# A change to a kernel

A Trainium2 kernel in raw Bass for eight cores. Each change is traced through the code before it is run; then its result is given, and at the end why.

## The kernel

This version passes the check below. Parts that the changes do not touch are left out, as marked.

~~~python
import math
import contextlib
import numpy as np
import ml_dtypes
import concourse.bass as bass
import concourse.mybir as mybir
F32 = mybir.dt.float32
BF16 = mybir.dt.bfloat16
I32 = mybir.dt.int32
AF = mybir.ActivationFunctionType
ALU = mybir.AluOpType
AX = mybir.AxisListType
D = 1024
DC = 32
DHR = 32
H = 8
DK = 128
E = 8
FF = 2048
EPS = 1e-5
# ... lines 21 to 26 stand in the diff
SEM_NAMES = (["qc", "qk", "qwo", "qkk", "qz", "x0", "x1", "x2", "x3", "sc", "xs", "o0", "o1", "o2",
              "xr0", "xr1", "xr2", "xr3", "g0", "g1", "y0", "y1", "y2", "y3"]
             + ["w%d" % i for i in range(NW)]
# ... lines 30 to 37 stand in the diff
RKPOS = A5POS + 5
def gate_steps(n):
    out = []
    if n < 3 * GLEN:
        for nm, o in GPOS.items():
# ... lines 43 to 90 left out
        for ft in range(16):
# ... lines 92 to 106 left out
def build_nc(T):
    NT = T // 128
# ... lines 109 to 115 left out
    dx = nc.dram_tensor("x", [T, D], F32, kind="ExternalInput").ap()
    dy = nc.dram_tensor("y", [T, D], F32, kind="ExternalOutput").ap()
    dw = {}
    for nm, shp in [("wdq", [D, DC]), ("wdkv", [D, DC]), ("wkr", [D, DHR]),
                    ("wuq", [DC, H * DK]), ("wuk", [DC, H * DK]), ("wuv", [DC, H * DK]),
                    ("wqr", [DC, H * DHR]), ("wo_attn", [H * DK, D]),
                    ("rw", [E, D]), ("wg", [E, D, FF]), ("wp", [E, D, FF]), ("wexp", [E, FF, D]),
                    ("bdq", [DC]), ("bdkv", [DC]), ("bkr", [DHR]),
                    ("buq", [H * DK]), ("buk", [H * DK]), ("buv", [H * DK]),
# ... lines 125 to 151 stand in the diff
        ]:
            S[nm] = en(nc.sbuf_tensor("s_" + nm, shp, dt)).ap()
        pb = en(nc.psum_tensor("psum8", [128, 4096], F32)).ap()
        pbf = pb.bitcast(BF16)
        m = {s: en(nc.semaphore("sem_" + s)) for s in SEM_NAMES}
        block = en(nc.Block())
        ring = S["ring"]
        xn = S["moe"].rearrange("p (i d) -> p i d", i=NT)
        hT = S["moe"][:, 0:16 * CAP].rearrange("p (f t) -> p f t", f=16)
        xsb = S["moe"][:, 16 * CAP:16 * CAP + 5 * D].rearrange("p (j d) -> p j d", j=5)
        WO = ring[:, 8:10, :].rearrange("p a (c d) -> p (a c) d", d=D)
        xin = ring[:, 10:12, :].rearrange("p a b -> p (a b)").bitcast(F32).rearrange("p (s d) -> p s d", s=4)
# ... lines 164 to 175 stand in the diff
        lav = S["la"].rearrange("p (i e) -> p i e", e=8)
        gexv = S["gex"].rearrange("p (i e) -> p i e", e=8)
        laT = S["la"].rearrange("p (i e) -> p e i", e=8)
        gexT = S["gex"].rearrange("p (i e) -> p e i", e=8)
        gs = S["gs"]
        cs = S["cs"]
# ... lines 182 to 187 stand in the diff
            return pbf[:, b * 1024: b * 1024 + w]
        def slot(k):
            return pb[:, k * 1024:(k + 1) * 1024]
        @block.sync
        def _(q):
            for nm in ("eyeb", "eyef", "onesf", "onesb", "ltri", "ec"):
                q.dma_start(out=S[nm], in_=dw[nm]).then_inc(m["qc"], 16)
            for dst, src in [(S["bcat"][0:32, :], "bdkv"), (S["bcat"][32:64, :], "bkr"), (S["bcat"][64:96, :], "bdq")]:
                q.dma_start(out=dst, in_=dw[src].rearrange("(p o) -> p o", o=1),
                            allow_slow_non_contiguous=True).then_inc(m["qc"], 16)
            for dst, src, w in [(S["rbB"], "rb", 8), (S["bkvB"], "bdkv", 32), (S["tmpB"][:, 0:1], "temp", 1)]:
                q.dma_start(out=dst, in_=dw[src].rearrange("(o d) -> o d", o=1).broadcast_to([128, w]),
                            allow_slow_non_contiguous=True).then_inc(m["qc"], 16)
            for i in range(NT):
# ... lines 202 to 212 stand in the diff
                r0 = e * CAP
                q.dma_start(out=xsb[:, 0:4, :], in_=dxs[r0:r0 + 512, :].rearrange("(j p) d -> p j d", p=128)
                            ).then_inc(m["xs"], 16)
                q.dma_start(out=xsb[0:32, 4, :], in_=dxs[r0 + 512:r0 + CAP, :]).then_inc(m["xs"], 16)
            q.wait_ge(m["sc"], 2 * NT * 16)
# ... lines 218 to 232 left out
            for i in range(NT):
                if i == 0:
                    q.wait_ge(m["t_o"], 5 * E)
                if i >= 4:
                    q.wait_ge(m["v_y"], i - 3)
                    q.dma_start(out=dy[(i - 4) * 128:(i - 3) * 128, :], in_=xb[:, i % 4, :]).then_inc(
                        m["y%d" % (i % 4)], 16)
                    q.wait_ge(m["y%d" % (i % 4)], 16 * (i // 4))
                q.dma_start(out=xb[:, i % 4, :], in_=dx[i * 128:(i + 1) * 128, :]).then_inc(m["xr%d" % (i % 4)], 16)
            for i in range(NT - 4, NT):
                q.wait_ge(m["v_y"], i + 1)
# ... lines 244 to 255 stand in the diff
                (S["wcat"][:, :, 0:32], dw["wdkv"].rearrange(cp, p=128)),
                (S["wcat"][:, :, 32:64], dw["wkr"].rearrange(cp, p=128)),
                (S["wcat"][:, :, 64:96], dw["wdq"].rearrange(cp, p=128)),
                (S["wcat"][:, :, 104:136], dw["wdkv"].rearrange(cp, p=128)),
            ]:
                g.dma_start(out=dst, in_=src).then_inc(m["qk"], 16)
            g.dma_start(out=WO, in_=dw["wo_attn"].rearrange("(c p) d -> p c d", p=128)).then_inc(m["qwo"], 16)
# ... lines 263 to 281 left out
            g.wait_ge(m["x3"], 16 * (NT // 4))
            for i in range(8):
                load_w(0, i)
            g.wait_ge(m["t_wp"], 2)
            load_w(0, 8)
            load_w(0, 9)
# ... lines 288 to 299 stand in the diff
            for s in range(3):
                g.wait_ge(m["o%d" % s], 16 * len(range(s, 5 * E, 3)))
            for i in range(NT):
                if i >= 2:
# ... lines 304 to 318 stand in the diff
            for h in range(H):
# ... lines 320 to 333 stand in the diff
                xk = xbk[B % 2]
                t.wait_ge(m["v_tr"], 4 * B + 4)
                if B >= 1:
                    t.wait_ge(m["s_pj"], B)
                for c in range(8):
                    mm = t.matmul(pb[0:96, 2 * 512:3 * 512], S["wcat"][:, c, 0:96], xk[:, c, :],
                                  start=(c == 0), stop=(c == 7))
                mm.then_inc(m["t_pj"], 1)
# ... lines 342 to 345 left out
                for j in range(4):
                    for c in range(8):
                        mm = t.matmul(pb[:, 3 * 512 + 40 * j:3 * 512 + 40 * (j + 1)], xk[:, c, j * 128:(j + 1) * 128],
                                      S["wcat"][:, c, 96:136], start=(c == 0), stop=(c == 7))
                mm.then_inc(m["t_tm"], 1)
            for i in range(NT):
# ... lines 352 to 354 left out
                for c in range(8):
                    mm = t.transpose(bankb(i % 2)[:, c * 128:(c + 1) * 128], xn[:, i, c * 128:(c + 1) * 128], S["eyeb"])
# ... lines 357 to 359 left out
                if i == 10:
                    t.wait_ge(m["qwo"], 16)
                    t.wait_ge(m["v_pre"], 6)
                    for gg in range(2):
                        for dh in range(2):
                            for h4 in range(4):
                                h = 4 * gg + h4
                                mm = t.matmul(pb[32 * h4:32 * h4 + 32, (4 + 2 * gg + dh) * 512:(5 + 2 * gg + dh) * 512],
# ... lines 368 to 487 left out
            def x_tile(e, j):
# ... lines 489 to 492 left out
                for c in range(8):
                    mm = t.transpose(bankb(2 * k)[:, c * 128:c * 128 + r], xsb[0:r, j, c * 128:(c + 1) * 128],
# ... lines 495 to 498 left out
            for e in range(E):
                for ft in range(16):
                    if ft == 0:
                        t.wait_ge(m["v_x"], 5 * (e + 1))
                    for i, nm, sem in ((0, "G", "t_g"), (1, "P", "t_p")):
# ... lines 504 to 507 left out
                        wt = ring[:, wi, :].rearrange("p (c f) -> p c f", c=8)
                        for c in range(8):
                            for th in range(2):
                                mm = t.matmul(bank(2 * k + th, HC), wt[:, c, (ft % 4) * 128:(ft % 4 + 1) * 128],
                                              S["xT"][:, c, th * HC:(th + 1) * HC], start=(c == 0), stop=(c == 7))
                        mm.then_inc(m[sem], 1)
                for j in range(5):
                    k = mtake(("O", e, j))
                    r = 128 if j < 4 else 32
                    for f in range(16):
# ... lines 518 to 521 left out
                        wt = ring[:, 8 + f // 4, :].rearrange("p (f d) -> p f d", f=4)
                        for dh in range(2):
                            mm = t.matmul(pb[0:r, (2 * k + dh) * 512:(2 * k + dh + 1) * 512],
                                          hT[:, f, j * 128:j * 128 + r], wt[:, f % 4, dh * 512:(dh + 1) * 512],
                                          start=(f == 0), stop=(f == 15))
                        if j == 4 and f % 4 == 3 and f < 15:
                            mm.then_inc(m["t_wf"], 1)
                    mm.then_inc(m["t_o"], 1)
# ... lines 530 to 539 stand in the diff
                          ).then_inc(m["v_pre"], 1)
            v.wait_ge(m["t_pre"], 2)
# ... lines 542 to 551 stand in the diff
            v.wait_ge(m["v_t"], 1)
            v.reciprocal(tp[:, 2:3], tp[:, 1:2]).then_inc(m["v_t"], 1)
            v.wait_ge(m["v_t"], 2)
            v.tensor_scalar(S["rbB"], S["rbB"], tp[:, 2:3], None, ALU.mult).then_inc(m["v_t"], 1)
# ... lines 556 to 566 left out
                v.scalar_tensor_tensor(S["nmr"][:, i:i + 1], S["mv"][:, i, 0:1], -1.0, S["rsd"][:, i, 0:1],
                                       ALU.mult, ALU.mult).then_inc(m["v_nm"], 1)
                v.tensor_scalar_add(S["rsd"][:, i, 1:2], S["rsd"][:, i, 0:1], 1.0).then_inc(m["v_nm"], 1)
# ... lines 570 to 582 left out
                v.tensor_tensor(S["ckt"][:, 4 * B:4 * B + 4, :], src[:, :, 8:40],
                                S["bkvB"].unsqueeze(1).broadcast_to([128, 4, 32]), ALU.add).then_inc(m["v_tm"], 1)
# ... lines 585 to 597 left out
                        v.tensor_copy(S["wpr"][:, gg, :], slot(2 + gg)).then_inc(m["v_pre"], 1)
# ... lines 599 to 601 left out
                        v.tensor_tensor(S["c0"][:, dh * 512:(dh + 1) * 512], pb[0:1, (4 + dh) * 512:(5 + dh) * 512],
                                        borow[:, dh * 512:(dh + 1) * 512], ALU.add).then_inc(m["v_pre"], 1)
# ... lines 604 to 609 left out
            def top2():
# ... lines 611 to 648 left out
                done(v.tensor_copy(S["cnt"], cs[:, 3, :]))
                done(v.reciprocal(gs[:, :, 2:3], gs[:, :, 1:2]))
                after()
                for k, mx in ((0, 3), (1, 5)):
                    ins = v.tensor_tensor(S["w12"][:, k, :], gs[:, :, mx:mx + 1].squeeze(2),
# ... lines 654 to 657 left out
            def slots_of(k):
                o = k * 1024
                v.wait_ge(m["t_gt"], 10)
                rk = pb[:, o:o + 128].rearrange("p (i e) -> p i e", e=8)
                v.tensor_tensor(gk, rk, S["ec"][:, 1:2, :].broadcast_to([128, NT, 8]), ALU.add).then_inc(m["v_g"], 1)
                v.tensor_scalar(gexv, rk, float(CAP), 1e6, ALU.is_ge, ALU.mult).then_inc(m["v_g"], 1)
                v.tensor_copy(S["rk"], pb[:, o:o + 128]).then_inc(m["v_t"], 1)
                v.reduce_max(gs[0:1, 0, 7:8], pb[0:1, o + 512:o + 520], axis=AX.X).then_inc(m["v_t"], 1)
                v.wait_ge(m["v_g"], 32)
                v.tensor_tensor(gk, gk, gexv, ALU.max).then_inc(m["v_g"], 1)
                v.wait_ge(m["v_g"], 33)
                v.tensor_tensor(gexv, oh1, gk, ALU.mult).then_inc(m["v_g"], 1)
                v.tensor_tensor(lav, oh2, gk, ALU.mult).then_inc(m["v_g"], 1)
                v.wait_ge(m["v_g"], 35)
                v.reduce_sum(gs[:, :, 0:1], gexv, axis=AX.X).then_inc(m["v_g"], 1)
# ... lines 673 to 680 stand in the diff
            def finish_unit(u):
                qb, gg = u // 2, u % 2
                v.wait_ge(m["t_pv"], 16 * (u + 1))
                if u >= 1:
                    v.wait_ge(m["v_un"], u)
                v.tensor_copy(S["ucp"], bank(6)).then_inc(m["v_uz"], 1)
                v.tensor_copy(S["zcp"], bank(7)).then_inc(m["v_uz"], 1)
                v.wait_ge(m["v_uz"], 2 * u + 2)
                v.reciprocal(S["rz"], S["zcp"]).then_inc(m["v_rz"], 1)
                v.reduce_max(S["zst"][:, u:u + 1], S["zcp"], axis=AX.X)
# ... lines 691 to 697 stand in the diff
                v.wait_ge(m["p_r"], i + 1)
                v.wait_ge(m["g%d" % (i % 2)], 32 * (i // 2 + 1))
                xt = xb[:, i % 4, :]
                v.scalar_tensor_tensor(xt, gb[:, i % 2, 0, :], S["w12"][:, 0, i:i + 1], xt, ALU.mult, ALU.add
                                       ).then_inc(m["v_cb"], 1)
                v.wait_ge(m["v_cb"], 2 * i + 1)
                v.scalar_tensor_tensor(xt, gb[:, i % 2, 1, :], S["w12"][:, 1, i:i + 1], xt, ALU.mult, ALU.add
                                       ).then_inc(m["v_cb"], 1)
                v.wait_ge(m["v_cb"], 2 * i + 2)
                v.wait_ge(m["t_y"], i + 1)
                v.tensor_tensor(xt, xt, slot(k), ALU.add).then_inc(m["v_y"], 1)
# ... lines 709 to 733 left out
                                v.tensor_scalar(cs[0:8, 1, :], S["eyef"][0:8, 0:8], gs[0:8, 0, 3:4], None, ALU.mult
                                                ).then_inc(m["v_g"], 1)
# ... lines 736 to 759 left out
            for e in range(E):
# ... lines 761 to 763 left out
                for ft in range(16):
                    k = POS_M[("P", e, ft)] % 4
                    n = 16 * e + ft
                    v.wait_ge(m["s_relu"], n + 1)
                    v.wait_ge(m["t_p"], n + 1)
                    v.tensor_tensor(hT[:, ft, :].rearrange("p (a b) -> p a b", a=2),
                                    S["rl"][:, n % 2, :].rearrange("p (a b) -> p a b", a=2),
                                    slot(k).rearrange("p (a b) -> p a b", a=2)[:, :, 0:HC], ALU.mult
                                    ).then_inc(m["v_h"], 1)
                if e + 1 < E:
# ... lines 774 to 781 stand in the diff
                if i == 0:
                    s.wait_ge(m["v_pre"], 1)
                s.wait_ge(m["v_st"], 3 * i + 3)
                s.activation(out=S["rsd"][:, i, 1:2], in_=S["mv"][:, i, 1:2], func=AF.Sqrt, bias=S["epsc"]
                             ).then_inc(m["s_sd"], 1)
            def evac_pj(B):
                s.wait_ge(m["t_pj"], B + 1)
                s.activation(out=S["P96"][0:96, B * 512:(B + 1) * 512], in_=pb[0:96, 2 * 512:3 * 512],
                             func=AF.Identity, bias=S["bcat"]).then_inc(m["s_pj"], 1)
            s.wait_ge(m["qc"], 12 * 16)
            sqrt(0)
            for i in range(NT):
                if i + 1 < NT:
                    sqrt(i + 1)
                s.wait_ge(m["v_nm"], 3 * i + 2)
                s.activation(out=xn[:, i, :], in_=xin[:, i % 4, :], func=AF.Identity, bias=S["nmr"][:, i:i + 1],
                             scale=S["rsd"][:, i, 0:1]).then_inc(m["s_xn"], 1)
# ... lines 799 to 834 left out
            for e in range(E):
                for ft in range(16):
# ... lines 837 to 841 left out
                    s.activation(out=S["rl"][:, n % 2, :].rearrange("p (a b) -> p a b", a=2),
                                 in_=slot(k).rearrange("p (a b) -> p a b", a=2)[:, :, 0:HC], func=AF.Relu
                                 ).then_inc(m["s_relu"], 1)
                for j in range(5):
                    k = POS_M[("O", e, j)] % 4
                    n = 5 * e + j
                    r = 128 if j < 4 else 32
                    s.wait_ge(m["t_o"], n + 1)
                    if n >= 3:
# ... lines 851 to 856 stand in the diff
    r = 128 if j < 4 else 32
    v.wait_ge(m["t_x"], 5 * e + j + 1)
    v.tensor_copy(S["xT"][:, :, j * 128:j * 128 + r], bankb(2 * k).rearrange("p (c t) -> p c t", c=8)[:, :, 0:r]
                  ).then_inc(m["v_x"], 1)
def make_in_map(x_core, inputs):
    f32 = np.float32
    mm = {"x": np.ascontiguousarray(np.asarray(x_core, f32))}
    key = {
# ... lines 865 to 869 left out
        "wg": "L0_ffn_wg", "wp": "L0_ffn_wp", "wexp": "L0_ffn_wo",
    }
    for k, src in key.items():
        mm[k] = np.ascontiguousarray(np.asarray(inputs[src], f32))
    mm["eyeb"] = np.eye(128, dtype=BF)
    mm["eyef"] = np.eye(128, dtype=f32)
# ... lines 876 to 883 stand in the diff
    x = np.asarray(inputs["L0_attn_h_t"], np.float32)
    B, T, _ = x.shape
    nc = build_nc(T)
    in_maps = [make_in_map(x[b], inputs) for b in range(B)]
    res = run_bass_kernel_spmd(nc, in_maps, core_ids=list(range(B)))
    return np.stack([np.asarray(r["y"], np.float32) for r in res.results], axis=0)
~~~

## The check

Each version is built for the chip and then run in the instruction-level simulator with its race detector on. The run must end, and the outputs must be finite and agree with the reference within bounds. A version can fail by a data race, a semaphore race, a deadlock, NaN or inf, wrong values, a read of memory that it has not written, or a refusal by the build. The simulator fills memory that was never written with NaN and refuses most reads of bytes that still belong to an earlier tile.

## Change 1, to the kernel above

~~~diff
--- before.py
+++ after.py
@@ -21,6 +21,8 @@
 SC = 1.0 / math.sqrt(DK + DHR)
 CAP = 544
 HC = CAP // 2
+REG = 2048
+ZMAX = 1e25
 ROWS = E * CAP
 NW = 12
 BF = ml_dtypes.bfloat16
@@ -30,8 +32,11 @@
              + ["t_pre", "t_tr", "t_pj", "t_tm", "t_q", "t_s", "t_pv", "t_uz", "t_gt", "t_wp",
                 "t_x", "t_g", "t_p", "t_o", "t_wf", "t_y",
                 "v_pre", "v_st", "v_nm", "v_tr", "v_tm", "v_q", "v_uz", "v_rz", "v_un", "v_g", "v_t",
-                "v_h", "v_x", "v_cb", "v_y",
-                "s_sd", "s_xn", "s_pj", "s_ex", "s_g", "s_relu", "s_ov", "p_r"])
+                "v_h", "v_x", "v_cb", "v_y", "v_zf", "v_fl", "v_fl2", "t_zf",
+                "s_sd", "s_xn", "s_pj", "s_ex", "s_g", "s_relu", "s_ov", "p_r"]
+             + ["r_z", "r_x", "r_xn", "r_sc", "r_sl", "r_xs", "r_w", "r_wo", "r_tx", "r_vx", "r_tg", "r_tp", "r_sr", "r_vh",
+                "r_to", "r_so", "r_st", "r_tq", "r_vq", "r_ts", "r_vm", "r_se", "r_te", "r_ve", "r_tu", "r_vz",
+                "r_vu", "r_tn", "r_vn", "r_ty", "r_g", "r_pr", "r_vc", "r_vy", "r_y"])
 GPOS = {"A1": 0, "A2": 1, "P1": 2, "P2": 3, "A3": 4, "P3": 5, "A4": 6}
 GLEN = 7
 A5POS = 3 * GLEN
@@ -125,27 +130,29 @@
                     ("bqr", [H * DHR]), ("bo", [D]), ("rb", [E]), ("temp", [1])]:
         dw[nm] = nc.dram_tensor(nm, shp, F32, kind="ExternalInput").ap()
     for nm, shp, dt in [("eyeb", [128, 128], BF16), ("eyef", [128, 128], F32), ("onesf", [128, 128], F32),
-                        ("onesb", [128, 128], BF16), ("ltri", [128, 128], BF16), ("ec", [128, 2, 8], F32)]:
+                        ("onesb", [128, 128], BF16), ("ltri", [128, 128], BF16), ("ec", [128, 3, 8], F32)]:
         dw[nm] = nc.dram_tensor(nm, shp, dt, kind="ExternalInput").ap()
-    dxs = nc.dram_tensor("xs_rows", [ROWS + 1, D], BF16, kind="Internal").ap()
-    dor = nc.dram_tensor("out_rows", [ROWS + 1, D], F32, kind="Internal").ap()
+    dxs = nc.dram_tensor("xs_rows", [ROWS, D], BF16, kind="Internal").ap()
+    dxs2 = nc.dram_tensor("xs_all", [E * REG, D], BF16, kind="Internal").ap()
+    dor2 = nc.dram_tensor("out_all", [E * REG, D], F32, kind="Internal").ap()
+    dor = nc.dram_tensor("out_rows", [ROWS, D], F32, kind="Internal").ap()
     with contextlib.ExitStack() as stack:
         en = stack.enter_context
         S = {}
         for nm, shp, dt in [
             ("eyeb", [128, 128], BF16), ("eyef", [128, 128], F32), ("onesf", [128, 128], F32),
-            ("onesb", [128, 128], BF16), ("ltri", [128, 128], BF16), ("ec", [128, 2, 8], F32),
+            ("onesb", [128, 128], BF16), ("ltri", [128, 128], BF16), ("ec", [128, 3, 8], F32),
             ("wcat", [128, 8, 136], BF16), ("bcat", [96, 1], F32),
             ("rbB", [128, 8], F32), ("bkvB", [128, 32], F32), ("tmpB", [128, 4], F32), ("epsc", [128, 1], F32),
             ("P96", [128, T], BF16), ("kk2", [128, T], BF16), ("ckt", [128, NT, 32], BF16),
-            ("Gt", [128, 8, 64], BF16), ("wpr", [128, 2, D], BF16), ("c0", [1, D], BF16),
+            ("Gt", [128, 8, 64], BF16), ("gcst", [128, 8], BF16), ("wpr", [128, 2, D], BF16), ("c0", [1, D], BF16),
             ("qt", [128, 2, 2, 512], BF16), ("Eb", [128, 6, 1024], BF16),
             ("ucp", [128, 512], F32), ("zcp", [128, 512], F32), ("rz", [128, 512], F32),
             ("un", [128, 2, T], BF16), ("zst", [128, 16], F32),
             ("bst", [128, 4, 12], F32), ("mv", [128, NT, 2], F32), ("rsd", [128, NT, 2], F32), ("nmr", [128, NT], F32),
             ("la", [128, 128], F32), ("gex", [128, 128], F32), ("gs", [128, 16, 8], F32), ("cs", [128, 4, 8], F32),
             ("oh1", [128, 128], F32), ("oh2", [128, 128], F32), ("gk", [128, 128], F32), ("selb", [128, 128], BF16), ("rk", [128, 128], F32),
-            ("sl", [128, 2, NT], I32), ("w12", [128, 2, NT], F32), ("cnt", [128, 8], BF16), ("fl", [1, 4], I32),
+            ("sl", [128, 4, NT], I32), ("w12", [128, 2, NT], F32), ("cnt", [128, 8], BF16), ("fl", [1, 4], I32),
             ("xT", [128, 8, CAP], BF16), ("ost", [128, 3, D], F32),
             ("moe", [128, 16 * D], BF16), ("ring", [128, NW, 4096], BF16),
             ("rl", [128, 2, CAP], BF16),
@@ -164,12 +171,12 @@
         xbk = [S["xT"][:, :, 0:512], S["Eb"].rearrange("p a b -> p (a b)")[:, 0:4096].rearrange(
             "p (c t) -> p c t", c=8)]
         pre = S["ost"].rearrange("p a b -> p (a b)").bitcast(BF16)
-        wuqe, wuk, wuv, rw8 = pre[0:33, 0:1024], pre[0:32, 1024:2048], pre[0:32, 2048:3072], pre[0:8, 3072:4096]
+        wuqe, wuke, wuv, rw8 = pre[0:33, 0:1024], pre[0:33, 1024:2048], pre[0:32, 2048:3072], pre[0:8, 3072:4096]
         wuqT = pre[:, 4096:4096 + 8 * 34].rearrange("p (h c) -> p h c", h=8)
-        wukT = pre[:, 4400:4400 + 256].rearrange("p (h c) -> p h c", h=8)
-        wuvT = pre[:, 4656:4656 + 256].rearrange("p (h c) -> p h c", h=8)
-        buvT = pre[:, 4912:4920]
-        buv8 = pre[0:8, 4928:5056]
+        wukT = pre[:, 4400:4400 + 272].rearrange("p (h c) -> p h c", h=8)
+        wuvT = pre[:, 4672:4672 + 256].rearrange("p (h c) -> p h c", h=8)
+        buvT = pre[:, 4928:4936]
+        buv8 = pre[0:8, 4944:5072]
         borow = pre[0:1, 5120:6144]
         xb = ring[:, 0:2, :].rearrange("p a b -> p (a b)").bitcast(F32).rearrange("p (s d) -> p s d", s=4)
         gb = ring[:, 2:4, :].rearrange("p a b -> p (a b)").bitcast(F32).rearrange("p (s k d) -> p s k d", s=2, k=2)
@@ -182,6 +189,18 @@
         oh1 = S["oh1"].rearrange("p (i e) -> p i e", e=8)
         oh2 = S["oh2"].rearrange("p (i e) -> p i e", e=8)
         gk = S["gk"].rearrange("p (i e) -> p i e", e=8)
+        rgx = ring[:, 0, :].bitcast(F32).rearrange("p (s d) -> p s d", s=2)
+        rxn = ring[:, 1, 0:D]
+        rwc = ring[:, 2:8, :]
+        rsl = ring[:, 1, 2 * D:2 * D + 128].bitcast(I32)[:, 0:2 * NT].rearrange("p (k i) -> p k i", k=2)
+        rxs = ring[:, 8, :].rearrange("p (j d) -> p j d", j=4)
+        rzr = ring[:, 1, D:2 * D]
+        rrl = ring[:, 1, 3 * D:3 * D + 512]
+        rqs, rcs = ring[:, 9, 0:128], ring[:, 9, 128:256]
+        rE, rET = ring[:, 10, 0:T], ring[:, 10, T:2 * T].rearrange("p (k q) -> p k q", k=NT)
+        rst = ring[:, 9, 256:272].bitcast(F32)
+        run = ring[:, 9, 512:768]
+        rgg = ring[:, 11, :].bitcast(F32).rearrange("p (k d) -> p k d", k=2)
         def bank(b, w=512):
             return pb[:, b * 512: b * 512 + w]
         def bankb(b, w=1024):
@@ -202,11 +221,10 @@
                 if i >= 4:
                     q.wait_ge(m["s_xn"], i - 3)
                 q.dma_start(out=xin[:, i % 4, :], in_=dx[i * 128:(i + 1) * 128, :]).then_inc(m["x%d" % (i % 4)], 16)
-            z = S["un"][:, 0, 0:2 * D]
+            z = S["un"][:, 0, 0:D]
             q.wait_ge(m["v_pre"], 1)
             q.dma_start(out=dxs[0:ROWS, :].rearrange("(j p) d -> p j d", p=128),
-                        in_=z[:, 0:D].unsqueeze(1).broadcast_to([128, ROWS // 128, D])).then_inc(m["qz"], 16)
-            q.dma_start(out=dor[ROWS:ROWS + 1, :], in_=z[0:1, :].bitcast(F32)).then_inc(m["qz"], 16)
+                        in_=z.unsqueeze(1).broadcast_to([128, ROWS // 128, D])).then_inc(m["qz"], 16)
             q.wait_ge(m["s_pj"], NB)
             q.dma_start(out=S["kk2"][64:128, :], in_=S["P96"][0:64, :]).then_inc(m["qkk"], 16)
             def load_xs(e):
@@ -244,12 +262,39 @@
                 q.dma_start(out=dy[i * 128:(i + 1) * 128, :], in_=xb[:, i % 4, :]).then_inc(m["y%d" % (i % 4)], 16)
             for s in range(4):
                 q.wait_ge(m["y%d" % s], 16 * (NT // 4))
+            q.wait_ge(m["v_fl"], 1)
+            bad = q.value_load(S["fl"][0:1, 1:2])
+            with q.If(bad > 0):
+                q.wait_ge(m["r_sl"], 8)
+                q.dma_start(out=dxs2.rearrange("(j p) d -> p j d", p=128),
+                            in_=rzr.unsqueeze(1).broadcast_to([128, E * REG // 128, D])).then_inc(m["r_z"], 16)
+                for i in range(NT):
+                    if i >= 1:
+                        q.wait_ge(m["r_xn"], i)
+                    q.dma_start(out=rgx[:, 0, :], in_=dx[i * 128:(i + 1) * 128, :]).then_inc(m["r_x"], 16)
+                q.wait_ge(m["r_sc"], 2 * NT * 16)
+                for b in range(E * 4):
+                    if b >= 1:
+                        q.wait_ge(m["r_tx"], b)
+                    q.dma_start(out=rxs, in_=dxs2[b * 512:(b + 1) * 512, :].rearrange("(j p) d -> p j d", p=128)
+                                ).then_inc(m["r_xs"], 16)
+                    for j in range(4):
+                        n = 4 * b + j
+                        q.wait_ge(m["r_so"], n + 1)
+                        q.dma_start(out=dor2[n * 128:(n + 1) * 128, :], in_=S["ost"][:, 0, :]).then_inc(m["r_st"], 16)
+                for i in range(NT):
+                    if i >= 1:
+                        q.wait_ge(m["r_y"], 16 * i)
+                    q.dma_start(out=rgx[:, 0, :], in_=dx[i * 128:(i + 1) * 128, :]).then_inc(m["r_x"], 16)
+                    q.wait_ge(m["r_vy"], i + 1)
+                    q.dma_start(out=dy[i * 128:(i + 1) * 128, :], in_=rgx[:, 0, :]).then_inc(m["r_y"], 16)
+                q.wait_ge(m["r_y"], 16 * NT)
         @block.gpsimd
         def _(g):
             cp = "(c p) m -> p c m"
             for dst, src in [
                 (rw8, dw["rw"]), (wuqe[0:32, :], dw["wuq"]), (wuqe[32:33, :], dw["buq"].rearrange("(o d) -> o d", o=1)),
-                (wuk, dw["wuk"]), (wuv, dw["wuv"]), (buv8, dw["buv"].rearrange("(h p) -> h p", p=128)),
+                (wuke[0:32, :], dw["wuk"]), (wuke[32:33, :], dw["buk"].rearrange("(o d) -> o d", o=1)), (wuv, dw["wuv"]), (buv8, dw["buv"].rearrange("(h p) -> h p", p=128)),
                 (borow, dw["bo"].rearrange("(o d) -> o d", o=1)),
                 (S["Gt"][64:96, :, 32:64], dw["wqr"].rearrange("p (h c) -> p h c", h=8)),
                 (S["Gt"][96:97, :, 32:64], dw["bqr"].rearrange("(o h c) -> o h c", o=1, h=8)),
@@ -288,12 +333,13 @@
             g.wait_ge(m["s_xn"], NT)
             load_w(0, 10)
             load_w(0, 11)
-            g.wait_ge(m["qz"], 2 * 16)
+            g.wait_ge(m["qz"], 16)
             g.wait_ge(m["v_t"], 29)
             for i in range(NT):
                 for k in range(2):
                     g.indirect_dma_start(out=dxs, out_offset=bass.IndirectOffsetOnAxis(ap=S["sl"][:, k, i:i + 1], axis=0),
-                                         in_=xn[:, i, :], in_offset=None).then_inc(m["sc"], 16)
+                                         in_=xn[:, i, :], in_offset=None,
+                                         bounds_check=ROWS - 1, oob_is_err=False).then_inc(m["sc"], 16)
             for e in range(1, E):
                 for i in range(NW):
                     load_w(e, i)
@@ -304,15 +350,50 @@
                     g.wait_ge(m["v_cb"], 2 * (i - 1))
                 for k in range(2):
                     g.indirect_dma_start(out=gb[:, i % 2, k, :], out_offset=None, in_=dor,
-                                         in_offset=bass.IndirectOffsetOnAxis(ap=S["sl"][:, k, i:i + 1], axis=0)
+                                         in_offset=bass.IndirectOffsetOnAxis(ap=S["sl"][:, 2 + k, i:i + 1], axis=0)
                                          ).then_inc(m["g%d" % (i % 2)], 16)
                 g.wait_ge(m["xr%d" % (i % 4)], 16 * (i // 4 + 1))
                 g.tensor_scalar(xb[:, i % 4, :], xb[:, i % 4, :], S["rsd"][:, i, 1:2], S["nmr"][:, i:i + 1],
                                 ALU.mult, ALU.add).then_inc(m["p_r"], 1)
+            g.wait_ge(m["v_fl"], 1)
+            bad = g.value_load(S["fl"][0:1, 1:2])
+            with g.If(bad > 0):
+                g.wait_ge(m["r_z"], 16)
+                for i in range(NT):
+                    g.wait_ge(m["r_xn"], i + 1)
+                    for k in range(2):
+                        g.indirect_dma_start(out=dxs2, out_offset=bass.IndirectOffsetOnAxis(ap=rsl[:, k, i:i + 1], axis=0),
+                                             in_=rxn, in_offset=None).then_inc(m["r_sc"], 16)
+                for b in range(E * 4):
+                    e = b // 4
+                    for k in range(4):
+                        if b >= 1 or k >= 1:
+                            g.wait_ge(m["r_vh"], 16 * b + 4 * k)
+                        for i, nm in ((0, "wg"), (1, "wp")):
+                            g.dma_start(out=rwc[:, i, :].rearrange("p (c f) -> p c f", c=8),
+                                        in_=dw[nm][e, :, k * 512:(k + 1) * 512].rearrange("(c p) f -> p c f", p=128)
+                                        ).then_inc(m["r_w"], 16)
+                    if b >= 1:
+                        g.wait_ge(m["r_to"], 4 * b)
+                    for k in range(4):
+                        g.dma_start(out=rwc[:, 2 + k, :].rearrange("p (f d) -> p f d", f=4),
+                                    in_=dw["wexp"][e, k * 512:(k + 1) * 512, :].rearrange("(f p) d -> p f d", p=128)
+                                    ).then_inc(m["r_wo"], 16)
+                g.wait_ge(m["r_st"], 16 * E * 16)
+                for i in range(NT):
+                    if i >= 1:
+                        g.wait_ge(m["r_vy"], i)
+                    for k in range(2):
+                        g.indirect_dma_start(out=rgg[:, k, :], out_offset=None, in_=dor2,
+                                             in_offset=bass.IndirectOffsetOnAxis(ap=rsl[:, k, i:i + 1], axis=0)
+                                             ).then_inc(m["r_g"], 16)
+                    g.wait_ge(m["r_x"], 16 * (NT + i + 1))
+                    g.tensor_scalar(rgx[:, 0, :], rgx[:, 0, :], S["rsd"][:, i, 1:2], S["nmr"][:, i:i + 1],
+                                    ALU.mult, ALU.add).then_inc(m["r_pr"], 1)
         @block.tensor
         def _(t):
             t.wait_ge(m["qc"], 12 * 16)
-            t.wait_ge(m["qk"], 13 * 16)
+            t.wait_ge(m["qk"], 14 * 16)
             for c in range(8):
                 mm = t.transpose(bankb(7)[:, c * 8:(c + 1) * 8], rw8[:, c * 128:(c + 1) * 128], S["eyeb"][0:8, 0:8])
             mm.then_inc(m["t_pre"], 1)
@@ -320,14 +401,14 @@
                 mm = t.transpose(bankb(6)[:, h * 34:h * 34 + 33], wuqe[:, h * 128:(h + 1) * 128], S["eyeb"][0:33, 0:33])
             mm.then_inc(m["t_pre"], 1)
             for h in range(H):
-                t.transpose(bankb(5)[:, h * 32:(h + 1) * 32], wuk[:, h * 128:(h + 1) * 128], S["eyeb"][0:32, 0:32])
+                t.transpose(bankb(5)[:, h * 34:h * 34 + 33], wuke[:, h * 128:(h + 1) * 128], S["eyeb"][0:33, 0:33])
             for h in range(H):
-                t.transpose(bankb(5)[:, 256 + h * 32:288 + h * 32], wuv[:, h * 128:(h + 1) * 128],
+                t.transpose(bankb(5)[:, 272 + h * 32:304 + h * 32], wuv[:, h * 128:(h + 1) * 128],
                             S["eyeb"][0:32, 0:32])
-            t.transpose(bankb(5)[:, 512:520], buv8, S["eyeb"][0:8, 0:8]).then_inc(m["t_pre"], 1)
+            t.transpose(bankb(5)[:, 528:536], buv8, S["eyeb"][0:8, 0:8]).then_inc(m["t_pre"], 1)
             t.wait_ge(m["v_pre"], 5)
             for h in range(H):
-                mm = t.matmul(pb[64:97, 4 * 512 + h * 32:4 * 512 + (h + 1) * 32], wuqT[:, h, 0:33], wukT[:, h, :],
+                mm = t.matmul(pb[64:97, 4 * 512 + h * 34:4 * 512 + h * 34 + 33], wuqT[:, h, 0:33], wukT[:, h, 0:33],
                               start=True, stop=True)
             mm.then_inc(m["t_pre"], 1)
             def project(B):
@@ -530,10 +611,87 @@
                     if e + 1 < E:
                         x_tile(e + 1, j)
             attention(UB, USES_B, POS_B, [[("s_ov", 5 * E)], [("s_ov", 5 * E)], [("s_ov", 5 * E), ("v_h", 16 * E)]])
+            t.wait_ge(m["v_zf"], 3)
+            t.wait_ge(m["v_uz"], 2 * 8)
+            t.matmul(bank(6)[0:1, 0:1], cs[:, 0, 3:4], S["onesf"][:, 0:1], start=True, stop=True).then_inc(m["t_zf"], 1)
+            t.wait_ge(m["v_fl"], 1)
+            bad = t.value_load(S["fl"][0:1, 1:2])
+            with t.If(bad > 0):
+                for b in range(E * 4):
+                    t.wait_ge(m["r_xs"], 16 * (b + 1))
+                    if b >= 1:
+                        t.wait_ge(m["r_so"], 4 * b)
+                    for j in range(4):
+                        for c in range(8):
+                            mm = t.transpose(bankb(j)[:, c * 128:(c + 1) * 128], rxs[:, j, c * 128:(c + 1) * 128], S["eyeb"])
+                    mm.then_inc(m["r_tx"], 1)
+                    t.wait_ge(m["r_vx"], b + 1)
+                    for ft in range(16):
+                        n = 16 * b + ft
+                        if n >= 1:
+                            t.wait_ge(m["r_vh"], n)
+                        if ft % 4 == 0:
+                            t.wait_ge(m["r_w"], 16 * (8 * b + 2 * (ft // 4) + 2))
+                        for i, sem in ((0, "r_tg"), (1, "r_tp")):
+                            wt = rwc[:, i, :].rearrange("p (c f) -> p c f", c=8)
+                            for c in range(8):
+                                mm = t.matmul(bank(i), wt[:, c, (ft % 4) * 128:(ft % 4 + 1) * 128], S["xT"][:, c, 0:512],
+                                              start=(c == 0), stop=(c == 7))
+                            mm.then_inc(m[sem], 1)
+                    t.wait_ge(m["r_vh"], 16 * (b + 1))
+                    t.wait_ge(m["r_wo"], 16 * 4 * (b + 1))
+                    for j in range(4):
+                        n = 4 * b + j
+                        if n >= 1:
+                            t.wait_ge(m["r_so"], n)
+                        for f in range(16):
+                            wt = rwc[:, 2 + f // 4, :].rearrange("p (f d) -> p f d", f=4)
+                            for dh in range(2):
+                                mm = t.matmul(bank(2 + dh), hT[:, f, j * 128:(j + 1) * 128],
+                                              wt[:, f % 4, dh * 512:(dh + 1) * 512], start=(f == 0), stop=(f == 15))
+                        mm.then_inc(m["r_to"], 1)
+                for i in range(NT):
+                    for h in range(H):
+                        n = H * i + h
+                        if n >= 1:
+                            t.wait_ge(m["r_vu"], n)
+                        if n == 0:
+                            t.wait_ge(m["r_so"], 16 * E)
+                        qs = S["P96"][64:97, i * 128:(i + 1) * 128]
+                        t.matmul(pb[0:64, 4 * 512:4 * 512 + 128], S["Gt"][64:97, h, :], qs, start=True, stop=True)
+                        t.matmul(pb[0:1, 5 * 512:5 * 512 + 128], S["gcst"][64:97, h:h + 1], qs, start=True, stop=True
+                                 ).then_inc(m["r_tq"], 1)
+                        t.wait_ge(m["r_vq"], 2 * n + 2)
+                        for k in range(4):
+                            t.matmul(bank(k), rqs[0:64, :], S["P96"][0:64, k * 512:(k + 1) * 512], start=True, stop=False)
+                            mm = t.matmul(bank(k), rcs[0:1, :], rrl[0:1, :], start=False, stop=True)
+                        mm.then_inc(m["r_ts"], 1)
+                        t.wait_ge(m["r_se"], n + 1)
+                        for k in range(NT):
+                            mm = t.transpose(bankb(4 + k // 8)[:, (k % 8) * 128:(k % 8 + 1) * 128],
+                                             rE[:, k * 128:(k + 1) * 128], S["eyeb"])
+                        mm.then_inc(m["r_te"], 1)
+                        t.wait_ge(m["r_ve"], n + 1)
+                        for k in range(NT):
+                            mm = t.matmul(bank(6, 32), rET[:, k, :], S["ckt"][:, k, :], start=(k == 0), stop=(k == NT - 1))
+                        mm.then_inc(m["r_tu"], 1)
+                    t.wait_ge(m["r_vu"], H * (i + 1))
+                    for gg in range(2):
+                        mm = t.transpose(bankb(7)[:, gg * 128:(gg + 1) * 128], run[:, gg * 128:(gg + 1) * 128], S["eyeb"])
+                    mm.then_inc(m["r_tn"], 1)
+                    t.wait_ge(m["r_vn"], i + 1)
+                    for dh in range(2):
+                        o = bank(4 + dh)
+                        for gg in range(2):
+                            t.matmul(o, S["un"][:, gg, i * 128:(i + 1) * 128], S["wpr"][:, gg, dh * 512:(dh + 1) * 512],
+                                     start=(gg == 0), stop=False)
+                        mm = t.matmul(o, S["onesb"][0:1, :], S["c0"][:, dh * 512:(dh + 1) * 512], start=False, stop=True)
+                    mm.then_inc(m["r_ty"], 1)
+                    t.wait_ge(m["r_vy"], i + 1)
         @block.vector
         def _(v):
             v.memset(S["epsc"], EPS)
-            v.memset(S["un"][:, 0, 0:2 * D], 0.0).then_inc(m["v_pre"], 1)
+            v.memset(S["un"][:, 0, 0:D], 0.0).then_inc(m["v_pre"], 1)
             v.memset(S["P96"][96:97, :], 1.0).then_inc(m["v_pre"], 1)
             v.wait_ge(m["t_pre"], 1)
             v.tensor_copy(S["wcat"][:, :, 96:104], bankb(7)[:, 0:64].rearrange("p (c e) -> p c e", c=8)
@@ -542,10 +700,12 @@
             v.tensor_copy(wuqT[:, :, 0:33], bankb(6)[:, 0:272].rearrange("p (h c) -> p h c", h=8)[:, :, 0:33]
                           ).then_inc(m["v_pre"], 1)
             v.wait_ge(m["t_pre"], 3)
-            v.tensor_copy(pre[:, 4400:4920], bankb(5)[:, 0:520]).then_inc(m["v_pre"], 1)
+            v.tensor_copy(wukT[:, :, 0:33], bankb(5)[:, 0:272].rearrange("p (h c) -> p h c", h=8)[:, :, 0:33])
+            v.tensor_copy(pre[:, 4672:4936], bankb(5)[:, 272:536]).then_inc(m["v_pre"], 1)
             v.wait_ge(m["t_pre"], 4)
-            v.tensor_copy(S["Gt"][64:97, :, 0:32], pb[64:97, 4 * 512:4 * 512 + 256].rearrange("p (h c) -> p h c", h=8)
-                          ).then_inc(m["v_pre"], 1)
+            gps = pb[64:97, 4 * 512:4 * 512 + 272].rearrange("p (h c) -> p h c", h=8)
+            v.tensor_copy(S["Gt"][64:97, :, 0:32], gps[:, :, 0:32])
+            v.tensor_copy(S["gcst"][64:97, :], gps[:, :, 32:33].squeeze(2)).then_inc(m["v_pre"], 1)
             v.wait_ge(m["qc"], 12 * 16)
             tp = S["tmpB"]
             v.tensor_scalar_max(tp[:, 1:2], tp[:, 0:1], 0.1).then_inc(m["v_t"], 1)
@@ -673,8 +833,10 @@
                 v.reduce_sum(gs[:, :, 1:2], lav, axis=AX.X).then_inc(m["v_g"], 1)
                 v.tensor_copy(S["fl"][0:1, 0:1], gs[0:1, 0, 7:8]).then_inc(m["v_t"], 1)
                 v.wait_ge(m["v_g"], 37)
-                v.tensor_scalar(S["sl"].rearrange("p k i -> p i k"), gs[:, :, 0:2], float(ROWS), None, ALU.min
-                                ).then_inc(m["v_t"], 1)
+                v.tensor_scalar(S["sl"][:, 2:4, :].rearrange("p k i -> p i k"), gs[:, :, 0:2], float(ROWS - 1), None,
+                                ALU.min)
+                v.tensor_scalar(S["sl"][:, 0:2, :].rearrange("p k i -> p i k"), gs[:, :, 0:2], float(ROWS), None,
+                                ALU.min).then_inc(m["v_t"], 1)
             def evac_q(u, k):
                 v.wait_ge(m["t_q"], u + 1)
                 v.tensor_copy(S["qt"][:, u % 2, :, :].rearrange("p a b -> p (a b)"), slot(k)).then_inc(m["v_q"], 1)
@@ -691,7 +853,7 @@
                 v.tensor_reduce(S["zst"][:, 8 + u:9 + u], S["zcp"], axis=AX.X, op=ALU.min).then_inc(m["v_rz"], 1)
                 v.wait_ge(m["v_rz"], 2 * u + 2)
                 if u == 0:
-                    v.wait_ge(m["qz"], 2 * 16)
+                    v.wait_ge(m["qz"], 16)
                 v.tensor_tensor(S["un"][:, gg, qb * 512:(qb + 1) * 512], S["ucp"], S["rz"], ALU.mult
                                 ).then_inc(m["v_un"], 1)
             def combine(i, k):
@@ -774,8 +936,81 @@
                     for j in range(5):
                         evac_moe_x(v, m, S, bankb, POS_M, e + 1, j)
             attention(UB, POS_B)
+            v.reduce_max(cs[:, 0, 0:1], S["zst"][:, 0:8], axis=AX.X).then_inc(m["v_zf"], 1)
+            v.tensor_reduce(cs[:, 0, 1:2], S["zst"][:, 8:16], axis=AX.X, op=ALU.min).then_inc(m["v_zf"], 1)
+            v.wait_ge(m["v_zf"], 2)
+            v.tensor_scalar(cs[:, 0, 0:1], cs[:, 0, 0:1], ZMAX, None, ALU.is_gt)
+            v.tensor_scalar(cs[:, 0, 2:3], cs[:, 0, 1:2], 1.0 / ZMAX, None, ALU.is_lt).then_inc(m["v_fl2"], 1)
+            v.wait_ge(m["v_fl2"], 1)
+            v.tensor_tensor(cs[:, 0, 3:4], cs[:, 0, 0:1], cs[:, 0, 2:3], ALU.add).then_inc(m["v_zf"], 1)
             for i in range(12, 16):
                 combine(i, POS_B[("O", i)] % 3)
+            v.tensor_scalar(gs[0:1, 0, 6:7], gs[0:1, 0, 7:8], float(CAP), None, ALU.is_gt).then_inc(m["v_fl2"], 1)
+            v.wait_ge(m["t_zf"], 1)
+            v.wait_ge(m["v_fl2"], 2)
+            v.tensor_tensor(gs[0:1, 0, 5:6], gs[0:1, 0, 6:7], bank(6)[0:1, 0:1], ALU.add).then_inc(m["v_fl2"], 1)
+            v.wait_ge(m["v_fl2"], 3)
+            v.tensor_scalar(S["fl"][0:1, 1:2], gs[0:1, 0, 5:6], 1.0, None, ALU.min).then_inc(m["v_fl"], 1)
+            v.wait_ge(m["v_fl"], 1)
+            bad = v.value_load(S["fl"][0:1, 1:2])
+            with v.If(bad > 0):
+                for i in range(4):
+                    v.wait_ge(m["y%d" % i], 16 * (NT // 4))
+                v.memset(rzr, 0.0).then_inc(m["r_sl"], 1)
+                v.memset(rrl, 1.0).then_inc(m["r_sl"], 1)
+                v.tensor_tensor(gk, S["rk"].rearrange("p (i e) -> p i e", e=8),
+                                S["ec"][:, 2:3, :].broadcast_to([128, NT, 8]), ALU.add).then_inc(m["r_sl"], 1)
+                v.wait_ge(m["r_sl"], 3)
+                v.tensor_tensor(gexv, oh1, gk, ALU.mult).then_inc(m["r_sl"], 1)
+                v.tensor_tensor(lav, oh2, gk, ALU.mult).then_inc(m["r_sl"], 1)
+                v.wait_ge(m["r_sl"], 5)
+                v.reduce_sum(gs[:, :, 0:1], gexv, axis=AX.X).then_inc(m["r_sl"], 1)
+                v.reduce_sum(gs[:, :, 1:2], lav, axis=AX.X).then_inc(m["r_sl"], 1)
+                v.wait_ge(m["r_sl"], 7)
+                v.tensor_copy(rsl.rearrange("p k i -> p i k"), gs[:, :, 0:2]).then_inc(m["r_sl"], 1)
+                for b in range(E * 4):
+                    v.wait_ge(m["r_tx"], b + 1)
+                    for j in range(4):
+                        ins = v.tensor_copy(S["xT"][:, :, j * 128:(j + 1) * 128], bankb(j).rearrange("p (c t) -> p c t", c=8))
+                    ins.then_inc(m["r_vx"], 1)
+                    for ft in range(16):
+                        n = 16 * b + ft
+                        v.wait_ge(m["r_sr"], n + 1)
+                        v.wait_ge(m["r_tp"], n + 1)
+                        v.tensor_tensor(hT[:, ft, 0:512], S["rl"][:, 0, 0:512], bank(1), ALU.mult).then_inc(m["r_vh"], 1)
+                for i in range(NT):
+                    for h in range(H):
+                        n = H * i + h
+                        v.wait_ge(m["r_tq"], n + 1)
+                        v.tensor_copy(rqs[0:64, :], pb[0:64, 4 * 512:4 * 512 + 128]).then_inc(m["r_vq"], 1)
+                        v.tensor_copy(rcs[0:1, :], pb[0:1, 5 * 512:5 * 512 + 128]).then_inc(m["r_vq"], 1)
+                        v.wait_ge(m["r_ts"], n + 1)
+                        v.reduce_max(rst[:, 0:1], pb[:, 0:T], axis=AX.X).then_inc(m["r_vz"], 1)
+                        v.wait_ge(m["r_vz"], 2 * n + 1)
+                        v.tensor_scalar(rst[:, 1:2], rst[:, 0:1], -SC, None, ALU.mult).then_inc(m["r_vm"], 1)
+                        v.wait_ge(m["r_te"], n + 1)
+                        v.tensor_copy(rET.rearrange("p k q -> p (k q)"), pbf[:, 4 * 1024:6 * 1024]).then_inc(m["r_ve"], 1)
+                        v.reciprocal(rst[:, 3:4], rst[:, 2:3]).then_inc(m["r_vz"], 1)
+                        v.wait_ge(m["r_tu"], n + 1)
+                        v.wait_ge(m["r_vz"], 2 * n + 2)
+                        if h == 0 and i >= 1:
+                            v.wait_ge(m["r_tn"], i)
+                        v.tensor_scalar(run[:, h * 32:(h + 1) * 32], bank(6, 32), rst[:, 3:4], None, ALU.mult
+                                        ).then_inc(m["r_vu"], 1)
+                    v.wait_ge(m["r_tn"], i + 1)
+                    v.tensor_copy(S["un"][:, :, i * 128:(i + 1) * 128], bankb(7)[:, 0:256].rearrange("p (k q) -> p k q", k=2)
+                                  ).then_inc(m["r_vn"], 1)
+                    v.wait_ge(m["r_pr"], i + 1)
+                    v.wait_ge(m["r_g"], 32 * (i + 1))
+                    xt = rgx[:, 0, :]
+                    for k in range(2):
+                        if k == 1:
+                            v.wait_ge(m["r_vc"], 2 * i + 1)
+                        v.scalar_tensor_tensor(xt, rgg[:, k, :], S["w12"][:, k, i:i + 1], xt, ALU.mult, ALU.add
+                                               ).then_inc(m["r_vc"], 1)
+                    v.wait_ge(m["r_vc"], 2 * i + 2)
+                    v.wait_ge(m["r_ty"], i + 1)
+                    v.tensor_tensor(xt, xt, pb[:, 4 * 512:6 * 512], ALU.add).then_inc(m["r_vy"], 1)
         @block.scalar
         def _(s):
             def sqrt(i):
@@ -851,6 +1086,33 @@
                         s.wait_ge(m["o%d" % (n % 3)], 16 * (n // 3))
                     s.activation(out=S["ost"][0:r, n % 3, :], in_=slot(k)[0:r, :], func=AF.Copy).then_inc(m["s_ov"], 1)
             attention(UB, POS_B)
+            s.wait_ge(m["v_fl"], 1)
+            bad = s.value_load(S["fl"][0:1, 1:2])
+            with s.If(bad > 0):
+                s.wait_ge(m["r_sl"], 8)
+                for i in range(NT):
+                    s.wait_ge(m["r_x"], 16 * (i + 1))
+                    if i >= 1:
+                        s.wait_ge(m["r_sc"], 32 * i)
+                    s.activation(out=rxn, in_=rgx[:, 0, :], func=AF.Identity, bias=S["nmr"][:, i:i + 1],
+                                 scale=S["rsd"][:, i, 0:1]).then_inc(m["r_xn"], 1)
+                for b in range(E * 4):
+                    for ft in range(16):
+                        n = 16 * b + ft
+                        s.wait_ge(m["r_tg"], n + 1)
+                        if n >= 1:
+                            s.wait_ge(m["r_vh"], n)
+                        s.activation(out=S["rl"][:, 0, 0:512], in_=bank(0), func=AF.Relu).then_inc(m["r_sr"], 1)
+                    for j in range(4):
+                        n = 4 * b + j
+                        s.wait_ge(m["r_to"], n + 1)
+                        if n >= 1:
+                            s.wait_ge(m["r_st"], 16 * n)
+                        s.activation(out=S["ost"][:, 0, :], in_=pb[:, 2 * 512:4 * 512], func=AF.Copy).then_inc(m["r_so"], 1)
+                for n in range(NT * H):
+                    s.wait_ge(m["r_vm"], n + 1)
+                    s.activation(out=rE, in_=pb[:, 0:T], func=AF.Exp, bias=rst[:, 1:2], scale=SC,
+                                 accum_out=rst[:, 2:3]).then_inc(m["r_se"], 1)
     return nc
 def evac_moe_x(v, m, S, bankb, pos, e, j):
     k = pos[("X", e, j)] % 4
@@ -876,8 +1138,8 @@
     mm["onesf"] = np.ones((128, 128), f32)
     mm["onesb"] = np.ones((128, 128), BF)
     mm["ltri"] = np.triu(np.ones((128, 128), f32), 1).astype(BF)
-    ec = np.stack([8.0 - np.arange(8), float(CAP) * np.arange(8)]).astype(f32)
-    mm["ec"] = np.ascontiguousarray(np.broadcast_to(ec[None], (128, 2, 8)))
+    ec = np.stack([8.0 - np.arange(8), float(CAP) * np.arange(8), float(REG) * np.arange(8)]).astype(f32)
+    mm["ec"] = np.ascontiguousarray(np.broadcast_to(ec[None], (128, 3, 8)))
     return mm
 def kernel(**inputs):
     from concourse.bass_utils import run_bass_kernel_spmd
~~~

### Trace

1. The diff, hunk by hunk.
- Constants REG=2048 and ZMAX; 39 semaphores added.
- `ec` grows to three rows; `dxs` and `dor` lose a row; `dxs2` and `dor2` are new; SBUF gains `gcst` and a four-row `sl`.
- `pre` is repacked: `wuke` has 33 rows, `wukT` 272 columns, and `wuvT`, `buvT`, `buv8` move.
- Views `rgx`, `rxn`, `rsl`, `rE` and others alias `ring`.
- sync: the zero source is D wide, one `qz` DMA goes, and a fallback `If` is added.
- gpsimd: a `buk` load, `qz` wait 16, bounds-checked scatter, gather through `sl[:, 2 + k]`, fallback.
- tensor: `qk` wait 14*16, transposes in bank 5 at stride 34, products in bank 4 at stride 34, a flag matmul in bank 6, fallback.
- vector: the matching evacuations, two `sl` writes, flag arithmetic, fallback. scalar: fallback.
- Host: a third `ec` row.

2. Space, per partition, T=2048. Constants through `epsc` come to 4248 B. `P96`, `kk2`, `ckt`, `Gt`, `gcst`, `wpr`, `c0` bring 20648. `qt`, `Eb`, `ucp`, `zcp`, `rz`, `un` bring 51368. The statistics and gate tensors through `fl` bring 56328. `xT` 8704, `ost` 12288, `moe` 32768, `ring` 98304, `rl` 2176 give 210568. The Trainium skill gives about 208 KiB usable, 212992 B. About 2.4 KB stays free. The printed semaphore names stay below the 256 on the core, of which some are reserved.

3. Loads. The gpsimd list is `rw8`, two `wuqe`, two `wuke`, `wuv`, `buv8`, `borow`, two `Gt`, four `wcat`: 14, and tensor waits `14 * 16`. Row 32 of `wuke` is written by the `buk` DMA before the transposes read it.

4. Does the repacked `pre` overlap? `wuqT` ends at 4368; `wukT` is 4400 to 4672; `wuvT` 4672 to 4928; `buvT` 4928 to 4936; `buv8` 4944 to 5072; `borow` starts at 5120. In bank 5, h=0 takes columns 0 to 32, h=3 102 to 134, h=7 238 to 270. The 33-element transpose zeroes one half-word after it, column 33 of each group, which nobody reads. `wuv` runs from 272 to 528 and `buv8` from 528 to 536. `pre[:, 4672:4936]` copies exactly those 264. Disjoint.

5. Counts of `v_pre`: `un` 1, `P96` 2, `wcat` 3, `wuqT` 4, the second bank-5 copy 5, and `gcst` 6. The first copy of each pair carries no increment; the later copy on the same FIFO engine carries it. Tensor's `v_pre` 5 covers both. In bank 4 the groups end at 7*34+33=271, inside 512 columns; the unwritten column 33 of each group is never copied, since the slices are `0:32` and `32:33`. M=33 at output partition 64 is the placement already in use.

6. Does removing one `qz` DMA strand a wait? One remains, total 16. The printed waits are gpsimd's and vector's `finish_unit`, both 16. The z DMA reads columns 0 to 1023 of `un`, exactly what the memset writes. Left-out lines could hold another `qz` wait; no printed line shows one.

7. Slot tables. `sl[:, 2:4]` is written first without an increment, then `sl[:, 0:2]` with one, so `v_t` still reaches 29 by the same count. In-range slots are equal in both halves. An overflow of 1e6 becomes ROWS=4352 for the scatter, refused by `bounds_check=ROWS - 1` with `oob_is_err=False`; the gather is clamped to 4351. That row of `dor` is stored by expert 7, j=4, and the gather follows the `o` semaphore waits. Such a token would get a wrong row, but its count exceeds CAP and raises the flag.

8. Is `zst` complete when the flag reads it? Units u=0 to 7 write columns u and 8+u. `reduce_max` has no increment, but the `tensor_reduce` after it does, and vector waits `v_rz` 2u+2, 16 at the last unit. All 16 columns are written.

9. Flag arithmetic. `v_zf` reaches 2 before `cs` is thresholded in place; the second threshold raises `v_fl2` to 1; the sum raises `v_zf` to 3. Tensor waits `v_zf` 3 and `v_uz` 16. The latter follows the last copies of banks 6 and 7, so the matmul into bank 6 meets no reader. The remaining output tiles use `POS_B % 3`, slots 0 to 2, banks 0 to 5. The operands are [128,1] fp32 each, both written.

10. Could the flag matmul deadlock with combines 12 to 15? Vector issues the `v_zf` instructions before those combines, and they need nothing from tensor. Tensor finishes `attention`, whose last releases come from scalar's `s_ex` and, for output tile 15, from combine 12, then issues the matmul. Vector waits `t_zf` only after combine 15. No cycle. `v_fl2` goes 2, 3, and the add takes one PSUM input; `v_fl` 1 precedes every `value_load`.

11. Who owns `gs[0:1, 0, 7:8]`? `slots_of` writes it, and the later `v_g` waits on the same queue cover its completion; no printed line writes column 7 afterwards. For balanced counts and ordinary exponent sums the flag is 0 and all five engines skip their branches. The inputs are not printed, so the branch has to be followed too.

12. Branch entry. Vector waits all `y` semaphores before writing `ring[:, 1]`. `r_sl` counts two memsets, add, two products, two sums, copy: 8, which sync and scalar await. `r_x`: trip 0 loads, scalar waits 16, and sync reloads `rgx` after `r_xn` 1. Scalar rewrites `rxn` after `r_sc` 32. At i=15 `r_sc` ends at 512, which sync waits.

13. Branch experts. For b=0, `rxs` arrives at 16, the transposes fill banks 0 to 3, and `r_vx` 1 frees them. At ft=0 tensor wants `r_w` 32, at ft=4 64; gpsimd reloads after `r_vh` 4. Block 31 ends at `r_vh` 512. Bank 0 is rewritten after `r_vh` n, which follows `r_sr` n. Banks 2 and 3 follow `r_so`. `ost` is reused after `r_st` 16n. `hT` of the next block is written after `r_tp`, issued behind all output matmuls. Gathers follow `r_st` 2048.

14. Branch attention. n=0 waits `r_so` 128; `r_vq` 2n+2 counts two copies. Scores fill banks 0 to 3; vector reads them and raises `r_vm`, and only then does scalar read them, so the two reads never meet in one bank. Transposes into banks 4 and 5 follow `r_se`, whose chain covers the `r_vq` copies. At n=127 `r_vz` is 256, and `r_vu` 128 releases the last transpose. The reads of `un` and the output in banks 4 and 5 follow `r_vn`; `r_vy` closes each trip.

15. Forecast. Nothing printed breaks on either path. The riskiest new access is the flag matmul into bank 6, closed by `t.wait_ge(m["v_uz"], 2 * 8)` after the last copies. What remains is unseen waits on `qz` and the builder's handling of five conditional blocks. A pass is expected.

Verdict before the run: it passes the check (chance of passing: 77 in 100).

### Result

The version passed the check. It also gave the right result on a Trainium2 chip.

## Why change 1 passed

A near version failed with a semaphore race:

~~~text
SemaphoreRace: PE (I-10872) waits for semaphore $185 sem_r_w >= 128, which can be met by Pool (I-1158) (incremented it to 112), Pool (I-1159) (incremented it to 128) and also by Pool (I-1162) (incremented it to 176), Pool (I-1163) (incremented it to 192): on hardware the wait may pass after either.
~~~

From that version to this one (the hunks that bear on the fault; 14 others are left out):

~~~diff
--- before.py
+++ after.py
@@ -23,5 +23,5 @@
 HC = CAP // 2
 REG = 2048
-ZMAX = 1.0
+ZMAX = 1e25
 ROWS = E * CAP
 NW = 12
@@ -35,5 +35,5 @@
                 "v_h", "v_x", "v_cb", "v_y", "v_zf", "v_fl", "v_fl2", "t_zf",
                 "s_sd", "s_xn", "s_pj", "s_ex", "s_g", "s_relu", "s_ov", "p_r"]
-             + ["r_z", "r_x", "r_xn", "r_sc", "r_sl", "r_xs", "r_w", "r_tx", "r_vx", "r_tg", "r_tp", "r_sr", "r_vh",
+             + ["r_z", "r_x", "r_xn", "r_sc", "r_sl", "r_xs", "r_w", "r_wo", "r_tx", "r_vx", "r_tg", "r_tp", "r_sr", "r_vh",
                 "r_to", "r_so", "r_st", "r_tq", "r_vq", "r_ts", "r_vm", "r_se", "r_te", "r_ve", "r_tu", "r_vz",
                 "r_vu", "r_tn", "r_vn", "r_ty", "r_g", "r_pr", "r_vc", "r_vy", "r_y"])
@@ -379,5 +379,5 @@
                         g.dma_start(out=rwc[:, 2 + k, :].rearrange("p (f d) -> p f d", f=4),
                                     in_=dw["wexp"][e, k * 512:(k + 1) * 512, :].rearrange("(f p) d -> p f d", p=128)
-                                    ).then_inc(m["r_w"], 16)
+                                    ).then_inc(m["r_wo"], 16)
                 g.wait_ge(m["r_st"], 16 * E * 16)
                 for i in range(NT):
@@ -632,5 +632,5 @@
                             t.wait_ge(m["r_vh"], n)
                         if ft % 4 == 0:
-                            t.wait_ge(m["r_w"], 16 * (12 * b + 2 * (ft // 4) + 2))
+                            t.wait_ge(m["r_w"], 16 * (8 * b + 2 * (ft // 4) + 2))
                         for i, sem in ((0, "r_tg"), (1, "r_tp")):
                             wt = rwc[:, i, :].rearrange("p (c f) -> p c f", c=8)
@@ -640,5 +640,5 @@
                             mm.then_inc(m[sem], 1)
                     t.wait_ge(m["r_vh"], 16 * (b + 1))
-                    t.wait_ge(m["r_w"], 16 * 12 * (b + 1))
+                    t.wait_ge(m["r_wo"], 16 * 4 * (b + 1))
                     for j in range(4):
                         n = 4 * b + j
~~~

The place most easily broken is how the fallback's weight loads are counted. In block 0 gpsimd issues the last `wg`/`wp` pair and then four `wexp` loads; `if b >= 1: g.wait_ge(m["r_to"], 4 * b)` does not act, so no wait stands between them.

In the near version all twelve loads raised `r_w`. At b=0, ft=12 its wait was 16*(0+6+2)=128, meant for the last pair (112, 128). The `wexp` loads, counted to 176 and 192, could supply those counts instead. The message names both pairs: at 16 a load, 176 and 192 are the eleventh and twelfth loads of block 0, the last two `wexp` loads. The Trainium skill, page "DMA: Bandwidth & Descriptors", says two DMAs on one queue need not complete in order, so tensor could read weights that have not landed.

Now the `wexp` loads raise `r_wo`. `r_w` reaches exactly 128 at that wait, and its next increments stand behind `g.wait_ge(m["r_vh"], 16 * b + 4 * k)`, at least 16, which follows the wait. `r_wo` needs 64 per block, and the next block's loads wait for `r_to`.

The near version's `ZMAX = 1.0` likely forced the branch. With 1e25 the branch was likely not run, so the pass does not test the fallback; that the fault is gone there is read from the code.

The trace in hindsight. The forecast was right, but the trace never mentions `r_wo`. Step 13 decided the fallback part: it rightly paired `r_w` 32 and 64 with the `r_vh` gates, but it did not come to the wait for 128 at ft=12, which the four ungated `wexp` loads could meet if they raised `r_w`. The 210568 bytes, fourteen `qk` loads, 39 semaphores and `r_st` 2048 recount. Step 6 rested on left-out lines for other `qz` waits, and step 7 relied on store lines left out; the pass settles both for the path that ran. The passing version's fallback (steps 12 to 14) was likely not run, on the chip either.

To carry over. When several DMAs on one queue raise one semaphore and a wait wants only the earlier ones, check that each later increment is ordered after that wait or after the increments it counts, or that the later loads have a semaphore of their own. A pass does not vouch for a conditional branch that its inputs left untaken.
